# Tanh-gated cross-attention and a gated feed-forward layer with FP4 values

A Trainium2 kernel in raw Bass, and a series of changes to it. Each change is traced through the code, then its result is given.

The kernel runs 16 groups, two per batch element, each holding eight heads and 24 score slots; groups 2 to 13 are three trips of a four-group loop. In each slot the tensor engine writes scores into one of two PSUM banks, the scalar engine takes their exponentials into `probs`, and the vector engine and Pool share the row sums. The attention products gather in `attn`, and all other matmul results pass through a four-bank PSUM ring whose order is fixed by `START`, `ring_keys` and `FINISH`, with `ring_full` and `ring_free` counted per bank. While one group is scored, the ring computes the queries, row maxima and shift of the next group, the projections of the previous one and the feed-forward layer of the previous batch element. Explicit semaphores such as `consts_v`, `consts_set`, `q_hi_done`, `sum_v` and `hid_done` order the engines, with `Turn` turning a group and loop trip into a count.

## The inputs

The reference program's inputs, by name, type and shape:

~~~text
x: float32 [8, 100, 128]
ctx_512: float32 [8, 1444, 64]
g_xattn: float32 [1]
g_ffn: float32 [1]
L0_xattn_Wq: float32 [128, 1024]
L0_xattn_Wk: float32 [64, 1024]
L0_xattn_Wv: float32 [64, 1024]
L0_xattn_Wo: float32 [1024, 128]
L0_xattn_bo: float32 [128]
L0_ffn_w_gate: float32 [352, 128]
L0_ffn_w_up: float32 [352, 128]
L0_ffn_w_down: float32 [128, 352]
~~~

## The kernel

This version passes the check below. Parts that the changes do not touch are left out, as marked.

~~~python
from contextlib import ExitStack
import concourse.bass as bass
from concourse import mybir
F32 = mybir.dt.float32
F32R = mybir.dt.float32r
I32 = mybir.dt.int32
ALU = mybir.AluOpType
ACT = mybir.ActivationFunctionType
AX = mybir.AxisListType
B, N, D = 8, 100, 128
M, C = 1444, 64
H = 16
INNER = H * C
F = 352
BLOCK = 16
HG = H // 2
ROWS = HG * N
HALF = ROWS // 2
GROUPS = 2 * B
CHUNKS = 12
PFULL = M // CHUNKS
EXTRA = M - PFULL * CHUNKS
CROWS = [PFULL + (c < EXTRA) for c in range(CHUNKS)]
COFF = [sum(CROWS[:c]) for c in range(CHUNKS + 1)]
TILES, TROWS = 7, 116
TSIZE = [min(TROWS, ROWS - t * TROWS) for t in range(TILES)]
MAXC = [0, 482, 964, M]
PROBS = 6
SLOTS = 2 * CHUNKS
SCORE_BANKS, RING_BANKS = 2, 4
SUM_V = [0, 3, 10, 11]
SUM_P = [1, 2, 4, 5, 6, 7, 8, 9]
ADDS_V, ADDS_P = len(SUM_V), len(SUM_P) - 1
assert all(CROWS[c] == CROWS[0] for c in SUM_V[:2] + SUM_P[:2])
EPS = 1e-5
EXPONENT = 0x7F800000
HALF_BIT = 0x00400000
FT = [128, 128, 96]
WALL = 3 * D + 3 * D + F
LINKS = 9
MAX_SLOTS = {slot: 2 if slot in (3, 5) else 1 for slot in range(1, 20)}
FFN_SLOTS = {0: ("zT", 0), 1: ("gate", 0), 2: ("up", 0), 20: ("hT", 0), 21: ("hT", 1), 23: ("down", 0)}
W_SLOTS = {slot: ("wT", i) for i, slot in enumerate(FFN_SLOTS)}
POST_SLOTS = {5: ("sum", 0), 7: ("proj", 0), 9: ("proj", 1)}
CTX_SLOTS = {12: ("ctx", 0), 15: ("ctx", 1), 18: ("ctx", 2)}
XT_SLOT = 16
SHIFT_SLOT = 22
def ring_keys(g, slot):
    keys = []
    pre = g + 1 < GROUPS
    if pre and slot in (0, 1):
        keys += [("q", slot)]
    if g % 2 and slot in FFN_SLOTS:
        keys += [(FFN_SLOTS if g >= 3 else W_SLOTS)[slot]]
    if g % 2 == 0 and g + 2 < GROUPS and slot in CTX_SLOTS:
        keys += [CTX_SLOTS[slot]]
    if g >= 1 and slot in POST_SLOTS:
        keys += [POST_SLOTS[slot]]
    if g % 2 == 0 and g + 2 < GROUPS and slot == XT_SLOT:
        keys += [("xT", 0)]
    if pre and slot in MAX_SLOTS:
        done = sum(n for s, n in MAX_SLOTS.items() if s < slot)
        keys += [("max", u) for u in range(done, done + MAX_SLOTS[slot])]
    if pre and slot == SHIFT_SLOT:
        keys += [("shift", 0)]
    return keys
START = [("wkT", 0), ("wqT", 0), ("xT", 0), ("A", 0), ("ctx", 0), ("q", 0), ("ctx", 1)]
BETWEEN = {1: ("ctx", 2), 2: ("q", 1), 6: ("wqT", 1), 8: ("A", 1), 10: ("wvT", 0), 12: ("vo", 0), 14: ("vo", 1), 16: ("vo", 2), 18: ("vo", 3)}
for _u in range(3 * TILES):
    START += ([BETWEEN[_u]] if _u in BETWEEN else []) + [("max", _u)]
START += [("shift", 0)]
FINISH = [("proj", 0), ("proj", 1), ("sum", 0), ("zT", 0), ("gate", 0), ("up", 0), ("hT", 0), ("hT", 1), ("down", 0)]
def number_ring():
    index, n = {}, 0
    for key in START:
        index[(-1, key)] = n
        n += 1
    for g in range(GROUPS):
        for slot in range(SLOTS):
            for key in ring_keys(g, slot):
# ... lines 81 to 86 left out
RING = number_ring()
RING_PER_LOOP = RING[(6, ("q", 0))] - RING[(2, ("q", 0))]
# ... lines 89 to 94 left out
class Turn:
    def __init__(self, g, p=0):
        self.g, self.p = g, p
    def count(self, per_group, plus):
        return per_group * self.g + plus + (4 * per_group) * self.p
    def batch(self, ahead=0):
        return self.g // 2 + ahead + 2 * self.p
    def parity(self, ahead=0):
        return (self.g // 2 + ahead) % 2
    def fills(self, ahead=0):
        return (self.g // 2 + ahead) // 2 + 1 + self.p
    def ring(self, key):
        i = RING[(self.g, key)]
        assert self.g >= 1 or isinstance(self.p, int)
        return i % RING_BANKS, i // RING_BANKS + 1 + (RING_PER_LOOP // RING_BANKS) * self.p
    def before(self):
        return Turn(self.g - 1, self.p)
def xattn_ffn(nc, x, ctx_in, g_xattn, g_ffn, Wq, Wk, Wv, Wo, bo, w_gate, w_up, w_down, out):
    with ExitStack() as es:
        def sb(name, shape, dt=F32):
            return es.enter_context(nc.sbuf_tensor(name, shape, dt))
        def sem(name):
            return es.enter_context(nc.semaphore(name))
        scores = es.enter_context(nc.psum_tensor("scores", [128, SCORE_BANKS, 512], F32))
        attn = es.enter_context(nc.psum_tensor("attn", [128, 2, 512], F32))
        ring = es.enter_context(nc.psum_tensor("ring", [128, RING_BANKS, 512], F32))
# ... lines 121 to 221 left out
        def wait_reads(engine, *uses, own=None):
            last = {}
            for t, key in uses:
                bank, n = t.ring(key)
                if bank != own and (bank not in last or RING[(t.g, key)] > last[bank][0]):
                    last[bank] = (RING[(t.g, key)], n)
            for bank, (_, n) in last.items():
                engine.wait_ge(ring_free[bank], n)
        def added(t, c, back=0):
            own, per, done = (SUM_V, ADDS_V, sum_v) if c in SUM_V else (SUM_P, ADDS_P, sum_p)
            return done, t.count(per, max(own.index(c), 1) - per * back)
        def all_groups(engine, group, finish):
            for g in (0, 1):
                group(Turn(g))
            with engine.Fori(0, (GROUPS - 4) // 4) as p:
                for g in (2, 3, 4, 5):
                    group(Turn(g, p))
            for g in (GROUPS - 2, GROUPS - 1):
                group(Turn(g))
            finish(Turn(GROUPS))
        def fp4(engine, link, src, dst, mag, step, small, rows, links, base):
# ... lines 243 to 266 left out
            op.then_inc(links, 1)
        def weights_fp4(engine, link):
            if link == 0:
                engine.wait_ge(ffn_in, 80)
            fp4(engine, link, w_raw[:, :], w_fp4[:, :], w_abs[:, :], w_t[:, :], w_small, 128, wq4, 0)
        def swiglu(engine, t, step):
            if step == 0:
                wait_reads(engine, (t, ("gate", 0)))
                engine.tensor_tensor(e_gate[0:N, :], e_gate[0:N, :], ones[0:N, 0:1].to_broadcast([N, F]), ALU.add).then_inc(hid_done, 1)
            elif step == 1:
                wait_reads(engine, (t, ("up", 0)))
                engine.tensor_tensor(hid[0:N, :], gate[0:N, :], up[0:N, :], ALU.mult).then_inc(hid_done, 1)
            else:
                engine.wait_ge(hid_done, 3 * t.batch() - 1)
                engine.wait_ge(sigmoid_done, 2 * t.batch())
                engine.tensor_tensor(hid[0:N, :], hid[0:N, :], e_gate[0:N, :], ALU.mult).then_inc(hid_done, 1)
        @block.sync
        def _(sp):
            def load_ctx(b, par):
                for i in range(2):
                    sp.dma_start(ctx_n[0:PFULL, par, :, i, :], ctx_in[b, 0:PFULL * CHUNKS, :].rearrange("(p c) d -> p c d", c=CHUNKS)).then_inc(ctx_loaded[par], 16)
                    sp.dma_start(ctx_n[PFULL:PFULL + 1, par, 0:EXTRA, i, :], ctx_in[b, PFULL * CHUNKS:M, :].rearrange("(p c) d -> p c d", c=EXTRA)).then_inc(ctx_loaded[par], 16)
            def load_x(b, par):
                sp.dma_start(x_in[0:N, par, :], x[b, :, :]).then_inc(x_loaded[par], 16)
            sp.dma_start(wk[:, :], Wk).then_inc(wk_in, 16)
            sp.dma_start(wq[:, :], Wq).then_inc(wq_in, 16)
            load_x(0, 0)
            load_ctx(0, 0)
            sp.dma_start(tanh_x[:, :], g_xattn.partition_broadcast(128)).then_inc(small_in, 16)
            sp.dma_start(tanh_f[:, :], g_ffn.partition_broadcast(128)).then_inc(small_in, 16)
            sp.dma_start(bo_bc[:, :], bo.partition_broadcast(128)).then_inc(small_in, 16)
            sp.dma_start(wv[:, :], Wv).then_inc(wvo_in, 16)
            sp.dma_start(wo[:, :, :], Wo.rearrange("(j p) n -> p j n", p=128)).then_inc(wvo_in, 16)
            sp.wait_ge(consts_v, 3)
            for i, w in enumerate((w_gate, w_up)):
                at = w_raw[:, i * 3 * D:(i + 1) * 3 * D].rearrange("p (k n) -> p k n", k=3)
                sp.dma_start(at[:, 0:2, :], w[0:256, :].rearrange("(k p) n -> p k n", p=128)).then_inc(ffn_in, 16)
                sp.dma_start(at[0:FT[2], 2, :], w[256:F, :]).then_inc(ffn_in, 16)
            sp.dma_start(w_raw[:, 6 * D:], w_down).then_inc(ffn_in, 16)
            def store(t):
                b, par = t.batch(-1), t.parity(-1)
                wait_reads(sp, (t, ("down", 0)))
                sp.dma_start(out[b, :, :], y_out[0:N, par, :]).then_inc(stored[par], 16)
            def group(t):
                if t.g % 2 == 0 and t.g + 2 < GROUPS:
                    if t.g >= 2:
                        sp.wait_ge(res_done, t.batch())
                        sp.wait_ge(ln1_done, t.batch())
                    load_x(t.batch(1), t.parity(1))
                    if t.g >= 2:
                        sp.wait_ge(pv_done, t.count(12, 0))
                    load_ctx(t.batch(1), t.parity(1))
                if t.g % 2 and t.g >= 3:
                    store(t)
            def finish(t):
                store(t)
                for par in range(2):
                    sp.wait_ge(stored[par], 16 * (B // 2 + 1))
            all_groups(sp, group, finish)
        @block.gpsimd
        def _(pool):
            pool.memset(ident[:, :], 0.0).then_inc(consts_set, 1)
            pool.memset(ones[:, :], 1.0).then_inc(consts_set, 1)
            pool.memset(minus_half[:, :], -0.5).then_inc(consts_set, 1)
            pool.memset(eps[:, :], EPS).then_inc(consts_set, 1)
            pool.wait_ge(consts_set, 4)
            pool.affine_select(out=ident[:, :], in_=ident[:, :], compare_op=ALU.not_equal, fill=1.0, base=0,
                               pattern=[[-1, 128]], channel_multiplier=1).then_inc(consts_set, 1)
            def rstd_of(stat, which, stats_sem, count, eps_sem, rstd_sem, done):
                pool.wait_ge(stats_sem, count)
                pool.tensor_tensor(stat[0:N, 7:8], stat[0:N, 7:8], eps[0:N, :], ALU.add).then_inc(eps_sem, 1)
                pool.wait_ge(eps_sem, done)
                pool.tensor_tensor(rstd[0:N, which:which + 1], stat[0:N, 7:8], minus_half[0:N, :], ALU.pow).then_inc(rstd_sem, 1)
            def add_heads(t, step):
                if step == 0:
                    wait_reads(pool, (t, ("proj", 0)), (t, ("proj", 1)))
                else:
                    pool.wait_ge(head_done, t.count(4, step - 4))
                if step < 3:
                    n = 4 >> step
                    pool.tensor_tensor(head_out[0:N, 0:n, :], head_out[0:N, 0:n, :], head_out[0:N, n:2 * n, :], ALU.add).then_inc(head_done, 1)
                else:
                    par = (t.g - 1) // 2 % 2
                    old = x_res if t.g % 2 else y
                    pool.tensor_tensor(y[0:N, par, :], old[0:N, par, :], head_out[0:N, 0, :], ALU.add).then_inc(head_done, 1)
            def residual(b, par, fills):
                pool.wait_ge(x_loaded[par], 16 * fills)
                pool.tensor_tensor(x_res[0:N, par, :], x_in[0:N, par, :], bo_bc[0:N, :], ALU.add).then_inc(res_done, 1)
            rstd_of(stats[:, 0, :], 0, ln1_stats, 2, ln1_eps, ln1_rstd, 1)
            pool.memset(shift_mask[:, :, :], 0.0).then_inc(consts_set, 1)
            pool.wait_ge(consts_set, 6)
            pool.affine_select(out=shift_mask[:, :, :], in_=shift_mask[:, :, :], compare_op=ALU.not_equal, fill=-1.0,
                               base=-C, pattern=[[-1, TILES], [0, TROWS]], channel_multiplier=1).then_inc(consts_set, 1)
            pool.wait_ge(consts_set, 7)
            for par in range(2):
                pool.memset(k_h1[par][C:C + TILES, :].bitcast(F32), 1.0).then_inc(consts_set, 1)
            pool.wait_ge(consts_set, 9)
            for par in range(2):
                pool.memset(y_out[:, par, :], 0.0).then_inc(stored[par], 16)
            pool.wait_ge(gates_set, 2)
            pool.tensor_tensor(bo_bc[:, :], bo_bc[:, :], tanh_x[:, 0:1].to_broadcast([128, D]), ALU.mult).then_inc(tbo_done, 1)
            pool.wait_ge(tbo_done, 1)
            residual(0, 0, 1)
            def add(t, c):
                i, r = SUM_P.index(c), CROWS[c]
                pool.wait_ge(probs_full, t.count(SLOTS, 2 * c + 2))
                if i == 1:
                    if t.g >= 2:
                        pool.wait_ge(sum_v, t.count(ADDS_V, -ADDS_V))
                    left = probs[0:r, SUM_P[0], :]
                else:
                    pool.wait_ge(sum_p, t.count(ADDS_P, i - 1))
                    left = acc_p[0:r, t.g % 2, :]
                pool.tensor_tensor(acc_p[0:r, t.g % 2, :], left, probs[0:r, c % PROBS, :], ALU.add).then_inc(sum_p, 1)
            def group(t):
                for c in range(CHUNKS):
                    if c == 2 and t.g % 2 == 0 and t.g + 2 < GROUPS:
                        rstd_of(stats[:, 0, :], 0, ln1_stats, 2 * t.batch(2), ln1_eps, ln1_rstd, t.batch(2))
                        residual(t.batch(1), t.parity(1), t.fills(1))
                    if c == 7 and t.g % 2 == 0 and t.g >= 2:
                        rstd_of(stats[:, 1, :], 1, ln2_stats, 2 * t.batch(), ln2_eps, ln2_rstd, t.batch())
                    if t.g % 2 and t.g >= 3 and c in (1, 2, 4):
                        swiglu(pool, t, (1, 2, 4).index(c))
                    if t.g == 0 and c in (4, 9):
                        weights_fp4(pool, 3 if c == 4 else 7)
                    if c == 5 and t.g >= 1:
                        for step in range(4):
                            add_heads(t, step)
                    if c in SUM_P[1:]:
                        add(t, c)
            def finish(t):
                rstd_of(stats[:, 1, :], 1, ln2_stats, 2 * t.batch(), ln2_eps, ln2_rstd, t.batch())
            all_groups(pool, group, finish)
        @block.scalar
        def _(act):
            def ring_use(t, key):
# ... lines 403 to 438 left out
                elif kind == "q":
                    half = (t.g + 1) % 2
                    act.activation(q_hh[:, half, k * HALF:(k + 1) * HALF], src[:, 0:HALF], ACT.Copy).then_inc(q_hi_done, 1)
                elif kind == "ctx":
                    a, b = COFF[4 * k], COFF[4 * k + 4]
# ... lines 444 to 447 left out
                elif kind == "xT":
                    par = 0 if t.g < 0 else t.parity(1)
                    act.activation(xT[:, par, :], src[:, 0:N], ACT.Copy).then_inc(free, 1)
                elif kind == "zT":
                    act.activation(zT[:, :], src[:, 0:N], ACT.Copy).then_inc(free, 1)
                elif kind == "proj":
                    if k == 0:
                        wait_reads(act, (t, ("sum", 0)))
                        if t.g >= 2:
                            act.wait_ge(head_done, t.count(4, -4))
                    for i in range(4):
                        h = 4 * k + i
                        op = act.activation(head_out[0:N, h, :], src[0:N, i * D:(i + 1) * D], ACT.Copy, scale=rsum[0:N, h:h + 1])
                    op.then_inc(free, 1)
                elif kind == "gate":
                    act.activation(e_gate[0:N, :], src[0:N, 0:F], ACT.Exp, scale=-1.0)
                    act.activation(gate[0:N, :], src[0:N, 0:F], ACT.Copy).then_inc(free, 1)
                elif kind == "up":
                    act.activation(up[0:N, :], src[0:N, 0:F], ACT.Copy).then_inc(free, 1)
                elif kind == "hT":
                    if k == 0:
                        act.activation(hT[:, 0:2, :], src[:, 0:2 * N], ACT.Copy).then_inc(free, 1)
                    else:
                        act.activation(hT[0:FT[2], 2, :], src[0:FT[2], 0:N], ACT.Copy).then_inc(free, 1)
            act.wait_ge(consts_v, 1)
            act.activation(unused[0:1, 1:2], unused[0:1, 1:2], ACT.Exp)
            act.wait_ge(consts_v, 2)
            for key in START:
                ring_use(Turn(-1), key)
                if key == ("q", 1):
                    act.wait_ge(small_in, 48)
                    act.activation(tanh_x[:, :], tanh_x[:, :], ACT.Tanh).then_inc(gates_set, 1)
                    act.activation(tanh_f[:, :], tanh_f[:, :], ACT.Tanh).then_inc(gates_set, 1)
            def copy_attn(t, k):
                act.wait_ge(pv_done, t.count(12, k - 1))
                act.activation(attn_sb[:, k * HALF:(k + 1) * HALF], attn[:, k, 0:HALF], ACT.Copy).then_inc(attn_copied, 1)
            def exps(t, slot):
                c, k = slot // 2, slot % 2
                r = CROWS[c]
                act.wait_ge(scores_full, t.count(SLOTS, slot + 1))
                old = c - PROBS
                if t.g > 0 or old >= 0:
                    back = old < 0
                    act.wait_ge(pv_done, t.count(12, old // 2 * 2 + k + 1))
                    if k == 0:
                        act.wait_ge(*added(t, old % CHUNKS, back))
                act.activation(probs[0:r, c % PROBS, k * HALF:(k + 1) * HALF], scores[0:r, slot % SCORE_BANKS, 0:HALF],
                               ACT.Exp).then_inc(probs_full, 1)
            def group(t):
                for slot in range(SLOTS):
                    exps(t, slot)
                    if t.g >= 1 and slot in (1, 3):
                        copy_attn(t, slot // 2)
                    for key in ring_keys(t.g, slot):
                        ring_use(t, key)
            def finish(t):
                copy_attn(t, 0)
                copy_attn(t, 1)
                for key in FINISH:
                    ring_use(t, key)
            all_groups(act, group, finish)
        @block.tensor
        def _(pe):
            pe.wait_ge(consts_set, 5)
            def ring_use(t, key):
                kind, k = key
                bank, n = t.ring(key)
                if t.g > 0 or n > 1:
                    pe.wait_ge(ring_free[bank], n - 1)
                dst = ring[:, bank, :]
                if kind == "wqT":
# ... lines 519 to 529 left out
                elif kind == "A":
                    wait_reads(pe, (t, ("wqT", k)), (t, ("wkT", 0)), own=bank)
                    for i in range(4):
                        j = 4 * k + i
                        mm = pe.matmul(dst[:, i * 128:(i + 1) * 128], wqT[:, j, :], wkT[:, j, :, :].rearrange("p r c -> p (r c)"), start=True, stop=True)
                elif kind == "vo":
                    wait_reads(pe, (t, ("wvT", 0)), own=bank)
                    r = k % 2
                    for i in range(4):
                        j = 4 * (k // 2) + i
                        mm = pe.matmul(dst[:, i * D:(i + 1) * D], wvT[64 * r:64 * r + C, j, :, :].rearrange("p i c -> p (i c)"), wo[64 * r:64 * r + C, j, :], start=True, stop=True)
                elif kind == "wT":
                    pe.wait_ge(wq4, LINKS)
                    if k in (0, 1, 5):
                        first = 0 if k == 0 else 3
# ... lines 545 to 549 left out
                elif kind == "q":
                    if t.g % 2 and k == 0:
                        if t.g < 0:
                            wait_reads(pe, (t, ("xT", 0)), (t, ("A", 0)), own=bank)
                        else:
                            wait_reads(pe, (t.before(), ("xT", 0)), own=bank)
                    if t.g == 0 and k == 0:
                        wait_reads(pe, (t.before(), ("A", 1)), own=bank)
                    par = (t.g + 1) // 2 % 2
                    for i in range(4):
                        h = HG * ((t.g + 1) % 2) + 4 * k + i
                        mm = pe.matmul(dst[:, i * N:(i + 1) * N], a_dup[:, h, :, :].rearrange("p i c -> p (i c)"), xT[:, par, :], start=True, stop=True)
                elif kind == "ctx":
                    par = t.parity(1)
                    if k == 0:
                        pe.wait_ge(ctx_loaded[par], 64 * t.fills(1))
                    for c in range(4 * k, 4 * k + 4):
                        r, a = CROWS[c], COFF[c] - COFF[4 * k]
                        mm = pe.transpose(dst[:, a:a + r], ctx_n[0:r, par, c, :, :].rearrange("p i d -> p (i d)"), ident[0:r, 0:r])
                elif kind == "xT":
                    pe.wait_ge(ln1_done, 1 if t.g < 0 else t.batch(2))
                    mm = pe.transpose(dst[:, 0:N], x_hat[0:N, :], ident[0:N, 0:N])
                elif kind == "max":
                    tile, part = k // 3, k % 3
                    if t.g < 0:
                        if k in (0, 9):
                            pe.wait_ge(q_hi_done, 1 + (k > 0))
                        if k < 3:
                            wait_reads(pe, (t, ("ctx", k)), own=bank)
                    elif k == 0:
                        pe.wait_ge(q_hi_done, t.count(2, 4))
                        if t.g % 2:
                            wait_reads(pe, *[(t.before(), ("ctx", used)) for used in range(3)], own=bank)
                    par = (t.g + 1) // 2 % 2
                    rows, a, b = TSIZE[tile], MAXC[part], MAXC[part + 1]
                    mm = pe.matmul(dst[0:rows, 0:b - a], q_hh[:, (t.g + 1) % 2, tile * TROWS:tile * TROWS + rows], k_hl[par][:, a:b], start=True, stop=True)
                elif kind == "shift":
                    pe.wait_ge(max_done, t.count(1, 2))
                    mm = pe.matmul(dst[C:C + TILES, 0:TROWS], maxes[0:TROWS, :], ident[0:TROWS, 0:TROWS], start=True, stop=True)
                elif kind == "sum":
                    pe.wait_ge(sum_v, t.count(ADDS_V, 0))
                    for h in range(HG):
                        mm = pe.matmul(dst[0:N, h:h + 1], acc_v[0:CROWS[0], (t.g + 1) % 2, h * N:(h + 1) * N], ones[0:CROWS[0], 0:1], start=True, stop=True)
                elif kind == "proj":
                    pe.wait_ge(attn_copied, t.count(2, k - 1))
                    if k == 0 and t.g == 1:
                        wait_reads(pe, *[(Turn(-1), ("vo", part)) for part in range(4)], own=bank)
                    for i in range(4):
                        h = 4 * k + i
                        mm = pe.matmul(dst[0:N, i * D:(i + 1) * D], attn_sb[:, h * N:(h + 1) * N], vo[:, HG * ((t.g + 1) % 2) + h, :], start=True, stop=True)
                elif kind == "zT":
                    pe.wait_ge(zq4, LINKS * t.batch())
                    mm = pe.transpose(dst[:, 0:N], z_fp4[0:N, :], ident[0:N, 0:N])
                elif kind in ("gate", "up"):
                    wait_reads(pe, (t, ("zT", 0)), own=bank)
                    mm = pe.matmul(dst[0:N, 0:F], zT[:, :], (gateT if kind == "gate" else upT)[:, :], start=True, stop=True)
                elif kind == "hT":
                    pe.wait_ge(hq4, LINKS * t.batch())
                    for i in (0, 1) if k == 0 else (2,):
                        mm = pe.transpose(dst[0:FT[i], (i % 2) * N:(i % 2 + 1) * N], h_fp4[0:N, 128 * i:128 * i + FT[i]], ident[0:N, 0:N])
                elif kind == "down":
                    wait_reads(pe, (t, ("hT", 0)), (t, ("hT", 1)), own=bank)
                    for i in range(3):
                        mm = pe.matmul(dst[0:N, 0:D], hT[0:FT[i], i, :], downT[0:FT[i], i, :], start=(i == 0), stop=(i == 2))
                mm.then_inc(ring_full[bank], 1)
            for key in START:
                ring_use(Turn(-1), key)
            def score_slot(t, slot):
                c, k = slot // 2, slot % 2
                par, half, r, a = t.parity(), t.g % 2, CROWS[c], COFF[c]
                if t.g > 0 or slot >= SCORE_BANKS:
                    pe.wait_ge(probs_full, t.count(SLOTS, slot + 1 - SCORE_BANKS))
                if slot == 0:
                    wait_reads(pe, *[(t.before(), key) for key in (("q", 0), ("q", 1), ("shift", 0))])
                    if t.g == 0:
                        pe.wait_ge(ctx_copied, 3)
                        pe.wait_ge(consts_set, 9)
                cols = slice(k * HALF, (k + 1) * HALF)
                dst = scores[0:r, slot % SCORE_BANKS, 0:HALF]
                pe.matmul(dst, k_hl[par][:, a:a + r], q_hh[:, half, cols], start=True, stop=False)
                pe.matmul(dst, k_h1[par][0:C + TILES, a:a + r], q_ls[0:C + TILES, half, cols], start=False, stop=True).then_inc(scores_full, 1)
            def attn_pair(t, i, back):
                j, k = i // 2, i % 2
                par = (t.g - back) // 2 % 2
                pe.wait_ge(probs_full, t.count(SLOTS, 4 * j + 3 + k - SLOTS * back))
                if j == 0 and t.g >= 1:
                    pe.wait_ge(attn_copied, t.count(2, k - 1))
                for i in range(2):
                    c = 2 * j + i
                    r = CROWS[c]
                    mm = pe.matmul(attn[64 * i:64 * i + C, k, 0:HALF], ctx_n[0:r, par, c, 0, :], probs[0:r, c % PROBS, k * HALF:(k + 1) * HALF],
                                   start=(j == 0), stop=(j == CHUNKS // 2 - 1))
                mm.then_inc(pv_done, 1)
            def group(t):
                for slot in range(SLOTS):
                    score_slot(t, slot)
                    for key in ring_keys(t.g, slot):
                        ring_use(t, key)
                    if slot % 2 == 0:
                        i = slot // 2 - 2
                        if i >= 0:
                            attn_pair(t, i, 0)
                        elif t.g >= 1:
                            attn_pair(t, i + CHUNKS, 1)
            def finish(t):
                for i in (CHUNKS - 2, CHUNKS - 1):
                    attn_pair(t, i, 1)
                for key in FINISH:
                    ring_use(t, key)
            all_groups(pe, group, finish)
        @block.vector
        def _(dve):
            w3 = w_raw[:, 0:6 * D].rearrange("p (w k n) -> p w k n", w=2, k=3)
            dve.memset(unused[:, :], 0.0).then_inc(consts_v, 1)
            dve.memset(wkT[:, :, :, :], 0.0).then_inc(consts_v, 1)
            dve.memset(w3[FT[2]:128, :, 2, :], 0.0).then_inc(consts_v, 1)
            dve.memset(max3[:, TILES - 1, :], 0.0).then_inc(consts_v, 1)
            def z_fp4_link(t, link):
                if link == 0:
                    dve.wait_ge(ln2_done, t.batch())
                fp4(dve, link, z[0:N, :], z_fp4[0:N, :], f_abs[0:N, 0:D], f_t[0:N, 0:D], f_small, N, zq4, LINKS * t.batch(-1))
            def h_fp4_link(t, link):
                if link == 0:
                    dve.wait_ge(hid_done, 3 * t.batch())
                fp4(dve, link, hid[0:N, :], h_fp4[0:N, :], f_abs[0:N, :], f_t[0:N, :], f_small, N, hq4, LINKS * t.batch(-1))
            def last_heads(t):
                par = t.parity(-1)
                wait_reads(dve, (t, ("sum", 0)))
                for i in range(4):
                    for k in range(2):
                        bank, n = t.ring(("proj", k))
                        h = 4 * k + i
                        if i == 0:
                            dve.wait_ge(ring_full[bank], n)
                        else:
                            dve.wait_ge(last_done[k], i)
# ... lines 686 to 688 left out
                        else:
                            chain = (y[0:N, par, :], head_out[0:N, 0, :])[k]
                            op = dve.scalar_tensor_tensor(out=chain, in0=part, scalar=rsum[0:N, h:h + 1], in1=chain, op0=ALU.mult, op1=ALU.add)
                        op.then_inc(last_done[k] if i < 3 else ring_free[bank], 1)
                wait_reads(dve, (t, ("proj", 0)), (t, ("proj", 1)))
                dve.tensor_tensor(y[0:N, par, :], y[0:N, par, :], head_out[0:N, 0, :], ALU.add).then_inc(head_done, 4)
            def sigmoid(t, half):
                if half == 0:
                    dve.wait_ge(hid_done, 3 * t.batch() - 2)
                cols = slice(half * F // 2, (half + 1) * F // 2)
                dve.reciprocal(e_gate[0:N, cols], e_gate[0:N, cols]).then_inc(sigmoid_done, 1)
            def ln_stats(step, src, stat, done, before):
                if step == 0:
                    dve.bn_stats(stat[0:N, 0:6], src).then_inc(done, 1)
                else:
                    dve.wait_ge(done, before + 1)
                    dve.memset(unused[0:1, 0:1], 0.0)
                    dve.bn_aggr(stat[0:N, 6:8], stat[0:N, 0:6]).then_inc(done, 1)
            def ln_apply(src, dst, stat, which, done):
                dve.tensor_scalar(dst, src, stat[0:N, 6:7], rstd[0:N, which:which + 1], ALU.subtract, ALU.mult).then_inc(done, 1)
            def ring_use(t, key):
                kind, k = key
                if kind not in ("q", "ctx", "max", "shift", "sum", "down") and key != ("wqT", 0):
                    return
                bank, n = t.ring(key)
                src, free = ring[:, bank, :], ring_free[bank]
                dve.wait_ge(ring_full[bank], n)
                if kind == "wqT":
                    dve.tensor_copy(wqT[:, 0:4, :], src.rearrange("p (j n) -> p j n", n=D)).then_inc(free, 1)
                elif kind == "q":
                    half = (t.g + 1) % 2
                    dve.wait_ge(q_hi_done, t.count(2, 2 + k + 1))
                    cols = slice(k * HALF, (k + 1) * HALF)
                    dve.tensor_tensor(q_ls[0:C, half, cols], src[0:C, 0:HALF], q_hh[0:C, half, cols].bitcast(F32), ALU.subtract).then_inc(free, 1)
                elif kind == "ctx":
                    par = t.parity(1)
                    dve.wait_ge(k_hi_done, 3 * t.batch(1) + k + 1)
                    a, b = COFF[4 * k], COFF[4 * k + 4]
                    if t.g < 0:
                        dve.tensor_copy(k_h1[par][0:C, a:b], k_hl[par][0:C, a:b].bitcast(F32)).then_inc(ctx_copied, 1)
                    dve.tensor_tensor(k_hl[par][C:128, a:b], src[C:128, 0:b - a], k_hl[par][C:128, a:b].bitcast(F32), ALU.subtract).then_inc(free, 1)
                elif kind == "max":
                    tile, part = k // 3, k % 3
                    rows = TSIZE[tile]
                    dve.tensor_reduce(max3[0:rows, tile, part:part + 1], src[0:rows, 0:MAXC[part + 1] - MAXC[part]], AX.X, ALU.max).then_inc(free, 1)
                elif kind == "shift":
                    dve.tensor_tensor(q_ls[C:C + TILES, (t.g + 1) % 2, :].rearrange("p (k n) -> p k n", k=TILES), shift_mask[C:C + TILES, :, :],
                                      src[C:C + TILES, 0:TROWS].rearrange("p (o n) -> p o n", o=1).to_broadcast([TILES, TILES, TROWS]), ALU.mult).then_inc(free, 1)
                elif kind == "sum":
                    dve.reciprocal(rsum[0:N, :], src[0:N, 0:HG]).then_inc(norm_done, 1)
                    dve.wait_ge(norm_done, t.count(1, 0))
                    dve.tensor_scalar(rsum[0:N, :], rsum[0:N, :], tanh_x[0:N, :], None, ALU.mult).then_inc(free, 1)
                elif kind == "down":
                    par = t.parity(-1)
                    dve.wait_ge(stored[par], 16 * t.fills(-1))
                    dve.scalar_tensor_tensor(out=y_out[0:N, par, :], in0=src[0:N, 0:D], scalar=tanh_f[0:N, :], in1=y[0:N, par, :],
                                             op0=ALU.mult, op1=ALU.add).then_inc(free, 1)
            def add(t, c):
                i, r = SUM_V.index(c), CROWS[c]
                dve.wait_ge(probs_full, t.count(SLOTS, 2 * c + 2))
                if i == 1:
                    left = probs[0:r, SUM_V[0], :]
                else:
                    dve.wait_ge(sum_v, t.count(ADDS_V, i - 1))
                    left = acc_v[0:r, t.g % 2, :]
                dve.tensor_tensor(acc_v[0:r, t.g % 2, :], left, probs[0:r, c % PROBS, :], ALU.add).then_inc(sum_v, 1)
            def add_last(t):
                r, par = CROWS[0], (t.g + 1) % 2
                dve.wait_ge(sum_p, t.count(ADDS_P, 0))
                dve.wait_ge(sum_v, t.count(ADDS_V, -1))
                dve.tensor_tensor(acc_v[0:r, par, :], acc_v[0:r, par, :], acc_p[0:r, par, :], ALU.add).then_inc(sum_v, 1)
            def max_tiles(t):
                wait_reads(dve, (t, ("max", 19)), (t, ("max", 20)))
                dve.tensor_reduce(maxes[0:TROWS, :], max3[0:TROWS, :, :], AX.X, ALU.max).then_inc(max_done, 1)
            def ln1(t, step):
                par = t.parity(1)
                if step < 2:
                    if step == 0:
                        dve.wait_ge(x_loaded[par], 16 * t.fills(1))
                    ln_stats(step, x_in[0:N, par, :], stats[:, 0, :], ln1_stats, 2 * t.batch(1))
                else:
                    dve.wait_ge(ln1_rstd, t.batch(2))
                    ln_apply(x_in[0:N, par, :], x_hat[0:N, :], stats[:, 0, :], 0, ln1_done)
            def ln2(t, step):
                b = t.batch(-1)
                par = t.parity(-1)
                if step < 2:
                    if step == 0:
                        dve.wait_ge(head_done, t.count(4, 0))
                    ln_stats(step, y[0:N, par, :], stats[:, 1, :], ln2_stats, 2 * b)
                else:
                    dve.wait_ge(ln2_rstd, t.batch())
                    ln_apply(y[0:N, par, :], z[0:N, :], stats[:, 1, :], 1, ln2_done)
            dve.wait_ge(x_loaded[0], 16)
            for step in range(2):
                ln_stats(step, x_in[0:N, 0, :], stats[:, 0, :], ln1_stats, 0)
            dve.wait_ge(ln1_rstd, 1)
            ln_apply(x_in[0:N, 0, :], x_hat[0:N, :], stats[:, 0, :], 0, ln1_done)
            dve.wait_ge(consts_v, 4)
            for key in START:
                if key[0] == "shift":
                    max_tiles(Turn(-1))
                    dve.wait_ge(consts_set, 7)
                ring_use(Turn(-1), key)
            dve.wait_ge(gates_set, 2)
            def group(t):
                even = t.g % 2 == 0
                for slot in range(SLOTS):
                    if slot == SHIFT_SLOT - 1 and t.g + 1 < GROUPS:
                        max_tiles(t)
                    for key in ring_keys(t.g, slot):
                        ring_use(t, key)
                    c = (slot - 3) // 2
                    if slot % 2 and c in SUM_V[1:]:
                        add(t, c)
                    if t.g >= 1 and slot == 1:
                        add(Turn(t.g - 1, t.p), CHUNKS - 1)
                    if t.g >= 1 and slot == 2:
                        add_last(t)
                    if even and t.g + 2 < GROUPS and slot in (1, 2, 8):
                        ln1(t, (1, 2, 8).index(slot))
                    if even and t.g >= 2:
                        if slot in (13, 14, 17):
                            ln2(t, (13, 14, 17).index(slot))
                        if slot >= 18:
                            for link in range(2 * (slot - 18), min(2 * (slot - 17), LINKS)):
                                z_fp4_link(t, link)
                    if not even and t.g >= 3 and slot in (4, 5):
                        sigmoid(t, slot - 4)
                    if not even and t.g >= 3 and 9 <= slot < 9 + LINKS:
                        h_fp4_link(t, slot - 9)
                    if t.g == 0 and slot in (3, 4, 5, 11, 12, 14, 22):
                        weights_fp4(dve, {3: 0, 4: 1, 5: 2, 11: 4, 12: 5, 14: 6, 22: 8}[slot])
            def finish(t):
                add(Turn(t.g - 1, t.p), CHUNKS - 1)
                add_last(t)
                for key in FINISH:
                    if key[0] == "proj":
                        continue
                    if key[0] == "zT":
                        last_heads(t)
                        for step in range(3):
                            ln2(t, step)
                        for link in range(LINKS):
                            z_fp4_link(t, link)
                    if key == ("hT", 0):
                        swiglu(dve, t, 0)
                        dve.wait_ge(hid_done, 3 * t.batch() - 2)
                        sigmoid(t, 0)
                        sigmoid(t, 1)
                        swiglu(dve, t, 1)
                        swiglu(dve, t, 2)
                        for link in range(LINKS):
                            h_fp4_link(t, link)
                    ring_use(t, key)
            all_groups(dve, group, finish)
_INS = ["x", "ctx_512", "g_xattn", "g_ffn", "L0_xattn_Wq", "L0_xattn_Wk", "L0_xattn_Wv", "L0_xattn_Wo", "L0_xattn_bo",
        "L0_ffn_w_gate", "L0_ffn_w_up", "L0_ffn_w_down"]
def kernel(**inputs):
# ... lines 848 to 852 left out
    for name in _INS:
        a = np.ascontiguousarray(inputs[name])
        arrays[f"in_{name}"] = a
        args.append(nc.dram_tensor(f"in_{name}", a.shape, mybir.dt.from_np(a.dtype), kind="ExternalInput").ap())
    args.append(nc.dram_tensor("out", (B, N, D), F32, kind="ExternalOutput").ap())
# ... lines 858 to 861 left out
~~~

## The check

Each version is built for the chip and then run in the instruction-level simulator with its race detector on. The run must end, and the outputs must be finite and agree with the reference within bounds. A version can fail by a data race (a PSUM bank conflict among them), a semaphore race, a deadlock, NaN or inf, wrong values, a read of memory that it has not written, or a refusal by the build. The simulator fills memory that was never written with NaN and refuses most reads of bytes that still belong to an earlier tile.

## Change 1, to the kernel above

~~~diff
--- before.py
+++ after.py
@@ -64,8 +64,8 @@
     if pre and slot == SHIFT_SLOT:
         keys += [("shift", 0)]
     return keys
-START = [("wkT", 0), ("wqT", 0), ("xT", 0), ("A", 0), ("ctx", 0), ("q", 0), ("ctx", 1)]
-BETWEEN = {1: ("ctx", 2), 2: ("q", 1), 6: ("wqT", 1), 8: ("A", 1), 10: ("wvT", 0), 12: ("vo", 0), 14: ("vo", 1), 16: ("vo", 2), 18: ("vo", 3)}
+START = [("wkT", 0), ("wqT", 0), ("xT", 0), ("A", 0), ("ctx", 0), ("q", 0)]
+BETWEEN = {1: ("ctx", 1), 2: ("ctx", 2), 3: ("q", 1), 6: ("wqT", 1), 8: ("A", 1), 10: ("wvT", 0), 12: ("vo", 0), 14: ("vo", 1), 16: ("vo", 2), 18: ("vo", 3)}
 for _u in range(3 * TILES):
     START += ([BETWEEN[_u]] if _u in BETWEEN else []) + [("max", _u)]
 START += [("shift", 0)]
@@ -297,7 +297,7 @@
             sp.dma_start(bo_bc[:, :], bo.partition_broadcast(128)).then_inc(small_in, 16)
             sp.dma_start(wv[:, :], Wv).then_inc(wvo_in, 16)
             sp.dma_start(wo[:, :, :], Wo.rearrange("(j p) n -> p j n", p=128)).then_inc(wvo_in, 16)
-            sp.wait_ge(consts_v, 3)
+            sp.wait_ge(consts_v, 2)
             for i, w in enumerate((w_gate, w_up)):
                 at = w_raw[:, i * 3 * D:(i + 1) * 3 * D].rearrange("p (k n) -> p k n", k=3)
                 sp.dma_start(at[:, 0:2, :], w[0:256, :].rearrange("(k p) n -> p k n", p=128)).then_inc(ffn_in, 16)
~~~

The change places `("ctx", 1)`, `("ctx", 2)` and `("q", 1)` later among the start-up `max` uses and lowers the sync engine's wait before the `w_raw` loads from `consts_v` 3 to 2. Two things are to be checked: whether each start-up `max` matmul reads only `k_hl` and `q_hh` columns already written, and whether the `w_raw` loads share no bytes with the memset of `w3`.

The new `START` puts `("ctx", 0)`, `("q", 0)`, `("max", 0)`, `("ctx", 1)`, `("max", 1)`, `("ctx", 2)`, `("max", 2)` and `("q", 1)` at ring indices 4 to 11. Parts 0, 1 and 2 read `k_hl` columns 0–481, 482–963 and 964–1443; the `ctx` uses write 0–483, 484–963 and 964–1443. Matmuls `k` 0 to 2 each wait for their own `ctx`, which now stands ahead of them, and the vector engine frees a `ctx` bank only after `k_hi_done` and its subtraction. Tiles 0 to 2 end at `q_hh` column 347, inside the first 400. From `k` 9 the wait is for `q_hi_done` 2, and `("q", 1)` precedes even `("max", 3)`. Every column read is written.

The memset of `w3` covers partitions 96–127 of `w_raw` columns 256–383 and 640–767. The loads fill those columns only on partitions 0–95, and otherwise columns 0–255, 384–639 and 768 onward. No byte is shared. `weights_fp4` link 0 reads both parts behind `ffn_in` 80, and the vector engine passes `consts_v` 4 before `START`.

Verdict: it passes the check.

Result: the version passed the check.

## Change 2, to the kernel above

~~~diff
--- before.py
+++ after.py
@@ -784,7 +784,7 @@
                 ln_stats(step, x_in[0:N, 0, :], stats[:, 0, :], ln1_stats, 0)
             dve.wait_ge(ln1_rstd, 1)
             ln_apply(x_in[0:N, 0, :], x_hat[0:N, :], stats[:, 0, :], 0, ln1_done)
-            dve.wait_ge(consts_v, 4)
+            dve.wait_ge(consts_v, 3)
             for key in START:
                 if key[0] == "shift":
                     max_tiles(Turn(-1))
~~~

The change lowers the vector engine's wait before its `START` loop from `consts_v` 4 to 3, so the memset of `max3[:, TILES - 1, :]` is no longer waited for there. Two things are to be checked: whether that memset is ordered before the reduces that write the last tile of `max3`, and whether `max_tiles` reads `max3` only after the memset has landed.

The memset of `max3[:, TILES - 1, :]` is the fourth vector instruction. Behind it come `bn_stats`, a memset and `bn_aggr`, which raises `ln1_stats` to 2. Pool's `rstd_of` waits for that 2 and then raises `ln1_rstd`, and the vector engine runs `dve.wait_ge(ln1_rstd, 1)` before `ln_apply` and before the changed line. The Trainium skill, in "VectorE: DVE Perf Modes", says that one intervening vector op removes a stale same-engine read; here at least four ops, and a wait on one of them, stand between. The memset is therefore finished before any `START` reduce, the writes of `k` 18 to 20 included.

Those three reduces write rows 0–103 of the last tile, since 800 − 6 × 116 = 104. `max_tiles` reads `max3[0:TROWS, :, :]`, 116 rows, so rows 104–115 come from the memset alone. It first waits for the bank counts of `("max", 19)` and `("max", 20)`, raised by reduces far behind the memset in the same queue. The threshold of 3 still covers `w3`, the third memset.

Verdict: it passes the check.

Result: the version passed the check.

## Change 3, to the kernel above

~~~diff
--- before.py
+++ after.py
@@ -571,15 +571,12 @@
                     mm = pe.transpose(dst[:, 0:N], x_hat[0:N, :], ident[0:N, 0:N])
                 elif kind == "max":
                     tile, part = k // 3, k % 3
-                    if t.g < 0:
-                        if k in (0, 9):
-                            pe.wait_ge(q_hi_done, 1 + (k > 0))
-                        if k < 3:
-                            wait_reads(pe, (t, ("ctx", k)), own=bank)
-                    elif k == 0:
-                        pe.wait_ge(q_hi_done, t.count(2, 4))
-                        if t.g % 2:
-                            wait_reads(pe, *[(t.before(), ("ctx", used)) for used in range(3)], own=bank)
+                    if k in (0, 9):
+                        pe.wait_ge(q_hi_done, t.count(2, 3 + (k > 0)))
+                    if t.g < 0 and k < 3:
+                        wait_reads(pe, (t, ("ctx", k)), own=bank)
+                    if t.g > 0 and t.g % 2 and k == 0:
+                        wait_reads(pe, *[(t.before(), ("ctx", used)) for used in range(3)], own=bank)
                     par = (t.g + 1) // 2 % 2
                     rows, a, b = TSIZE[tile], MAXC[part], MAXC[part + 1]
                     mm = pe.matmul(dst[0:rows, 0:b - a], q_hh[:, (t.g + 1) % 2, tile * TROWS:tile * TROWS + rows], k_hl[par][:, a:b], start=True, stop=True)
~~~

The change makes the `max` matmuls wait on `q_hi_done` in two steps in every group, at `k` 0 and `k` 9, where later groups waited once for both halves. Two things are to be checked: whether tiles 0 to 2 read only `q_hh` columns of the first half, and whether `t.count(2, 3 + (k > 0))` names the right `q_hi_done` increment in every group, start-up included.

The scalar engine's copy goes to `q_hh[:, half, k * HALF:(k + 1) * HALF]`: columns 0–399 for `("q", 0)` and 400–799 for `("q", 1)`. A `max` matmul of tile T reads up to 116 columns from 116T. Tiles 0 to 2 are `k` 0 to 8 and end at column 347. Tile 3 begins at `k` 9, reads columns 348–463 and is the first to cross 400. The wait at `k` 0 thus needs only the first copy, and the wait at `k` 9 stands ahead of every read of the second.

Start-up makes two `q_hi_done` increments, and each group g from 0 to 14 makes two more, in slots 0 and 1. The copies of group g are therefore numbers 2g + 3 and 2g + 4. `t.count(2, 3 + (k > 0))` is 2g + 3 + 8p at `k` 0 and 2g + 4 + 8p at `k` 9, and one loop trip is four groups, or eight increments. At g = −1 it gives 1 and 2, the start-up copies. The `ctx` waits keep their conditions: `k < 3` at start-up, and `k == 0` in odd groups.

Verdict: it passes the check.

Result: the version passed the check.

## Change 4, on top of change 2

~~~diff
--- before.py
+++ after.py
@@ -297,7 +297,7 @@
             sp.dma_start(bo_bc[:, :], bo.partition_broadcast(128)).then_inc(small_in, 16)
             sp.dma_start(wv[:, :], Wv).then_inc(wvo_in, 16)
             sp.dma_start(wo[:, :, :], Wo.rearrange("(j p) n -> p j n", p=128)).then_inc(wvo_in, 16)
-            sp.wait_ge(consts_v, 3)
+            sp.wait_ge(consts_v, 2)
             for i, w in enumerate((w_gate, w_up)):
                 at = w_raw[:, i * 3 * D:(i + 1) * 3 * D].rearrange("p (k n) -> p k n", k=3)
                 sp.dma_start(at[:, 0:2, :], w[0:256, :].rearrange("(k p) n -> p k n", p=128)).then_inc(ffn_in, 16)
@@ -660,7 +660,6 @@
         @block.vector
         def _(dve):
             w3 = w_raw[:, 0:6 * D].rearrange("p (w k n) -> p w k n", w=2, k=3)
-            dve.memset(unused[:, :], 0.0).then_inc(consts_v, 1)
             dve.memset(wkT[:, :, :, :], 0.0).then_inc(consts_v, 1)
             dve.memset(w3[FT[2]:128, :, 2, :], 0.0).then_inc(consts_v, 1)
             dve.memset(max3[:, TILES - 1, :], 0.0).then_inc(consts_v, 1)
~~~

The change removes the memset of `unused`, leaving three `consts_v` increments, and lowers the sync engine's wait from 3 to 2. Two things are to be checked: whether every remaining `consts_v` threshold still stands for the memset its waiter depends on, and whether the element `unused[0:1, 1:2]` that the scalar engine's first `ACT.Exp` reads has been written before it.

The vector engine's program now opens with the memsets of `wkT`, `w3` and `max3`, which raise `consts_v` to 1, 2 and 3. The sync engine's wait for 2 stands for `w3`, and the vector engine's wait for 3 stands for `max3`. The scalar engine's wait for 2 before `START` still covers `wkT`. Its opening `act.wait_ge(consts_v, 1)` is met by the memset of `wkT`, where it used to stand for `unused`.

Right behind that wait, as the scalar engine's first instruction, comes `act.activation(unused[0:1, 1:2], unused[0:1, 1:2], ACT.Exp)`. The removed line wrote the whole of `unused` ahead of increment 1. The memset inside `ln_stats` writes `unused[0:1, 0:1]`, which is element 0, and it too is not ordered ahead of the `ACT.Exp`. Element 1 is read before anything has filled it, so the version reads memory that it has not written.

The result goes back into the same scratch element, so a chip would only compute on a stray value; the rule broken is the simulator's.

Verdict: it reads memory that it has not written, or goes out of bounds.

Result: the version read memory that it had not written, or went out of bounds.

~~~text
RuntimeError: Attempt to read data for sbuf tensor unused (id: 10) accessed memory that's uninitialized
~~~

## Change 5, on top of change 3

~~~diff
--- before.py
+++ after.py
@@ -791,10 +791,10 @@
             def group(t):
                 even = t.g % 2 == 0
                 for slot in range(SLOTS):
-                    if slot == SHIFT_SLOT - 1 and t.g + 1 < GROUPS:
-                        max_tiles(t)
                     for key in ring_keys(t.g, slot):
                         ring_use(t, key)
+                    if slot == max(MAX_SLOTS) and t.g + 1 < GROUPS:
+                        max_tiles(t)
                     c = (slot - 3) // 2
                     if slot % 2 and c in SUM_V[1:]:
                         add(t, c)
~~~

The change moves `max_tiles` from the head of slot 21 to slot `max(MAX_SLOTS)`, after that slot's ring uses. Two things are to be checked: whether all 21 reduces into `max3` have completed when `max_tiles` reads it, and whether the previous `shift` matmul has finished reading `maxes` before `max_tiles` overwrites it.

`MAX_SLOTS` covers slots 1 to 19 with two uses in slots 3 and 5, 21 in all, so `("max", 20)` falls in slot 19 and `max(MAX_SLOTS)` is 19. The moved call stands after the `ring_use` loop of that slot, when all 21 reduces have been issued. `max_tiles` then runs `wait_reads(dve, (t, ("max", 19)), (t, ("max", 20)))`, and those bank counts are raised by the last two reduces themselves. The other 19 lie ahead of them in the same in-order queue, so `max3` is complete. The wait names only work already issued and cannot deadlock.

`maxes` is read by the `shift` matmul, whose `mm.then_inc(ring_full[bank], 1)` fires on its completion. The vector engine's own `shift` use, in slot 22 of group g − 1 or at the end of `START`, waits for that `ring_full` count. It is behind that wait long before slot 19 of group g, so the old values have been read. `max_done` still rises once per group, to g + 2, which is what `t.count(1, 2)` asks.

Verdict: it passes the check.

Result: the version passed the check.

## Change 6, to the kernel above

~~~diff
--- before.py
+++ after.py
@@ -38,8 +38,8 @@
 FT = [128, 128, 96]
 WALL = 3 * D + 3 * D + F
 LINKS = 9
-MAX_SLOTS = {slot: 2 if slot in (3, 5) else 1 for slot in range(1, 20)}
-FFN_SLOTS = {0: ("zT", 0), 1: ("gate", 0), 2: ("up", 0), 20: ("hT", 0), 21: ("hT", 1), 23: ("down", 0)}
+MAX_SLOTS = {slot: 2 if slot in (3, 5, 7) else 1 for slot in range(1, 19)}
+FFN_SLOTS = {2: ("zT", 0), 3: ("gate", 0), 4: ("up", 0), 20: ("hT", 0), 21: ("hT", 1), 23: ("down", 0)}
 W_SLOTS = {slot: ("wT", i) for i, slot in enumerate(FFN_SLOTS)}
 POST_SLOTS = {5: ("sum", 0), 7: ("proj", 0), 9: ("proj", 1)}
 CTX_SLOTS = {12: ("ctx", 0), 15: ("ctx", 1), 18: ("ctx", 2)}
~~~

The change packs the 21 `max` uses into slots 1 to 18 and moves `zT`, `gate` and `up`, with the matching `W_SLOTS` entries, to slots 2, 3 and 4. Two things are to be checked: whether `RING` still gives every engine consistent banks and counts in the new order, and whether `sigmoid`, still in slots 4 and 5, waits only on work that can complete without it.

`MAX_SLOTS` now holds 18 slots with three doubled, 18 + 3 = 21 uses, as many as there are tiles times parts. The tensor, scalar and vector engines and `number_ring` all walk `ring_keys` slot by slot, so one order numbers every use. Groups 2 to 5 hold 31 + 33 + 31 + 33 = 128 uses, 32 per bank and loop trip, and `("q", 0)` stays first in each group but the last, which has none. Groups 1 to 4 also hold 128, so `t.before()` at g = 2 steps alike.

`sigmoid` in slot 4 waits for `hid_done` 3·batch − 2, raised by Pool's `swiglu` step 0 at `c` 1, ahead of that group's adds. Step 0 waits for the scalar engine's `gate` copy in slot 3. The ring order of odd groups 3 to 13 is q 0, q 1, max 0, `zT`, max 1, `gate`, so `gate` reuses the bank of `("q", 1)`, which the vector engine frees in slot 1. `zT` waits for nine `zq4` links per batch, done in the even group before. The scalar engine's slots 0 to 3 wait on sums and attention pairs of the previous group. Nothing in this chain needs slot 4 of the vector engine.

Verdict: it passes the check.

Result: the version passed the check.

## Change 7, on top of change 3

~~~diff
--- before.py
+++ after.py
@@ -38,13 +38,19 @@
 FT = [128, 128, 96]
 WALL = 3 * D + 3 * D + F
 LINKS = 9
-MAX_SLOTS = {slot: 2 if slot in (3, 5) else 1 for slot in range(1, 20)}
-FFN_SLOTS = {0: ("zT", 0), 1: ("gate", 0), 2: ("up", 0), 20: ("hT", 0), 21: ("hT", 1), 23: ("down", 0)}
+MAX_SLOTS = {slot: 2 if slot in (3, 5, 7) else 1 for slot in range(1, 19)}
+FFN_SLOTS = {2: ("zT", 0), 3: ("gate", 0), 4: ("up", 0), 20: ("hT", 0), 21: ("hT", 1), 23: ("down", 0)}
 W_SLOTS = {slot: ("wT", i) for i, slot in enumerate(FFN_SLOTS)}
 POST_SLOTS = {5: ("sum", 0), 7: ("proj", 0), 9: ("proj", 1)}
 CTX_SLOTS = {12: ("ctx", 0), 15: ("ctx", 1), 18: ("ctx", 2)}
 XT_SLOT = 16
+MAX_TILES_SLOT = 19
 SHIFT_SLOT = 22
+LN2_SLOTS = [13, 14, 17]
+Z_SLOTS = [17, 18, 18, 19, 22, 22, 22, 23, 23]
+SIGMOID_SLOTS = [5, 6]
+H_SLOTS = [9, 10, 11, 12, 13, 14, 15, 16, 17]
+ADD_LAG, LAST_ADD_SLOT = 3, 0
 def ring_keys(g, slot):
     keys = []
     pre = g + 1 < GROUPS
@@ -791,29 +797,29 @@
             def group(t):
                 even = t.g % 2 == 0
                 for slot in range(SLOTS):
-                    if slot == SHIFT_SLOT - 1 and t.g + 1 < GROUPS:
-                        max_tiles(t)
                     for key in ring_keys(t.g, slot):
                         ring_use(t, key)
-                    c = (slot - 3) // 2
-                    if slot % 2 and c in SUM_V[1:]:
+                    if slot == MAX_TILES_SLOT and t.g + 1 < GROUPS:
+                        max_tiles(t)
+                    c = (slot - ADD_LAG) // 2
+                    if (slot - ADD_LAG) % 2 == 0 and c in SUM_V[1:]:
                         add(t, c)
-                    if t.g >= 1 and slot == 1:
-                        add(Turn(t.g - 1, t.p), CHUNKS - 1)
-                    if t.g >= 1 and slot == 2:
+                    if t.g >= 1 and slot == LAST_ADD_SLOT:
+                        add(t.before(), CHUNKS - 1)
+                    if t.g >= 1 and slot == LAST_ADD_SLOT + 1:
                         add_last(t)
                     if even and t.g + 2 < GROUPS and slot in (1, 2, 8):
                         ln1(t, (1, 2, 8).index(slot))
                     if even and t.g >= 2:
-                        if slot in (13, 14, 17):
-                            ln2(t, (13, 14, 17).index(slot))
-                        if slot >= 18:
-                            for link in range(2 * (slot - 18), min(2 * (slot - 17), LINKS)):
-                                z_fp4_link(t, link)
-                    if not even and t.g >= 3 and slot in (4, 5):
-                        sigmoid(t, slot - 4)
-                    if not even and t.g >= 3 and 9 <= slot < 9 + LINKS:
-                        h_fp4_link(t, slot - 9)
+                        if slot in LN2_SLOTS:
+                            ln2(t, LN2_SLOTS.index(slot))
+                        for link in [i for i in range(LINKS) if Z_SLOTS[i] == slot]:
+                            z_fp4_link(t, link)
+                    if not even and t.g >= 3:
+                        if slot in SIGMOID_SLOTS:
+                            sigmoid(t, SIGMOID_SLOTS.index(slot))
+                        if slot in H_SLOTS:
+                            h_fp4_link(t, H_SLOTS.index(slot))
                     if t.g == 0 and slot in (3, 4, 5, 11, 12, 14, 22):
                         weights_fp4(dve, {3: 0, 4: 1, 5: 2, 11: 4, 12: 5, 14: 6, 22: 8}[slot])
             def finish(t):
~~~

The change repacks the `max` and FFN slots and sets the vector engine's other work by named slot lists, moving `max_tiles`, the last adds, `sigmoid` and some `z_fp4_link` calls. Two things are to be checked: whether `max_tiles` in slot 19 follows every reduce into `max3`, and whether the moved `add`, `add_last`, `sigmoid` and `z_fp4_link` wait only on work that can complete without them.

`MAX_SLOTS` gives 18 + 3 = 21 uses and puts `("max", 20)` in slot 18. By slot 19 the vector engine has issued every reduce, and `max_tiles` waits for the bank counts that its own reduces 19 and 20 raise. `("shift", 0)` stays in slot 22 behind `max_done`.

In slot 0, `add(t.before(), CHUNKS - 1)` waits for `probs_full` 24g, the previous group's exponentials, and `sum_v` 4g − 2, the chunk 10 add of its slot 23. `add_last` in slot 1 waits for `sum_p` 7g, Pool's adds of that group, and `sum_v` 4g − 1, the slot 0 add. `sigmoid` in slot 5 waits for Pool's `swiglu` step 0 at `c` 1, which needs the `gate` copy of slot 3; Pool asks for `sigmoid_done` only at `c` 4. `z_fp4_link` 0 follows `ln2` step 2, which raises `ln2_done`, inside slot 17. The nine entries of `Z_SLOTS` rise to slot 23, and `zT` reads in slot 2 of the next group. None of these waits rests on later vector work.

Verdict: it passes the check.

Result: the version passed the check.

## Change 8, on top of change 7

~~~diff
--- before.py
+++ after.py
@@ -577,12 +577,15 @@
                     mm = pe.transpose(dst[:, 0:N], x_hat[0:N, :], ident[0:N, 0:N])
                 elif kind == "max":
                     tile, part = k // 3, k % 3
-                    if k in (0, 9):
-                        pe.wait_ge(q_hi_done, t.count(2, 3 + (k > 0)))
-                    if t.g < 0 and k < 3:
-                        wait_reads(pe, (t, ("ctx", k)), own=bank)
-                    if t.g > 0 and t.g % 2 and k == 0:
-                        wait_reads(pe, *[(t.before(), ("ctx", used)) for used in range(3)], own=bank)
+                    if t.g < 0:
+                        if k in (0, 9):
+                            pe.wait_ge(q_hi_done, 1 + (k > 0))
+                        if k < 3:
+                            wait_reads(pe, (t, ("ctx", k)), own=bank)
+                    elif k == 0:
+                        pe.wait_ge(q_hi_done, t.count(2, 4))
+                        if t.g % 2:
+                            wait_reads(pe, *[(t.before(), ("ctx", used)) for used in range(3)], own=bank)
                     par = (t.g + 1) // 2 % 2
                     rows, a, b = TSIZE[tile], MAXC[part], MAXC[part + 1]
                     mm = pe.matmul(dst[0:rows, 0:b - a], q_hh[:, (t.g + 1) % 2, tile * TROWS:tile * TROWS + rows], k_hl[par][:, a:b], start=True, stop=True)
~~~

The change returns the `max` matmuls of later groups to one wait at `k` 0 for both `q_hi_done` increments, keeping the repacked slots. Two things are to be checked: whether the scalar engine can make both `q_hh` copies while the tensor engine waits before the first `max` matmul, and whether that single wait covers every `q_hh` column that the tiles from `k` 9 onward read.

`ring_keys` lists `("q", 1)` before `("max", 0)` in slot 1, so the tensor engine has issued both `q` matmuls when it reaches `pe.wait_ge(q_hi_done, t.count(2, 4))`. The scalar engine, before its second copy, runs `exps` of slots 0 and 1 and, from group 1 on, `copy_attn(t, 0)`. The score matmuls of both slots are issued ahead of the wait. `copy_attn(t, 0)` asks for `pv_done` 12g − 1, and the pair that raises it, `attn_pair(t, i + CHUNKS, 1)` with i = −2, is issued in slot 0. The sums and older pairs that `exps` asks for belong to the previous group. Both copies can finish while the tensor engine stands at the wait.

Start-up makes two increments and groups 0 to g make 2g + 2, so 2g + 4 is the second copy of group g. The two copies cover columns 0–399 and 400–799. Tiles 3 to 6, from `k` 9 on, read columns 348–799 and come later in the tensor engine's program. At start-up the waits are for 1 at `k` 0 and 2 at `k` 9, and tiles 0 to 2 end at column 347.

Verdict: it passes the check.

Result: the version passed the check.
